# First full version: fused cross-attention and cosine/sine FFN block with hand-placed semaphores across five engines

A Trainium2 kernel in raw Bass, reviewed for correctness before it was run.

## The reference

~~~python
import numpy as np
import jax
import jax.numpy as jnp
def _softmax(x, axis=-1):
    return jax.nn.softmax(x, axis=axis)
def _gelu(x):
    return jax.nn.gelu(x, approximate=True)
def _silu(x):
    return jax.nn.silu(x)
def _sigmoid(x):
    return jax.nn.sigmoid(x)
def _layernorm(x, axis=-1, eps=1e-05):
    m = jnp.mean(x, axis=axis, keepdims=True)
    v = jnp.var(x, axis=axis, keepdims=True)
    return (x - m) / jnp.sqrt(v + eps)
def _scatter_add(tgt, idx, src, axis=0):
    return tgt.at[idx].add(src)
def _segment_sum(src, seg, n):
    return jax.ops.segment_sum(src, seg, n)
kernel_name = 'mk_xattn_ffn_d1_seqx_r2_90cb10'
def setup_inputs(seed: int=0):
    np.random.seed(seed)
    _w = jnp.asarray
    def _rec_inputs():
        import jax
        import jax.numpy as jnp
        _rk = jax.random.key(seed)
        x = 7.22e-05 + 1 * jax.random.normal(jax.random.fold_in(_rk, 1), (2, 2048, 512), jnp.float32)
        _lenS = 2048 - jax.random.randint(jax.random.fold_in(_rk, 7), (2,), 0, max(1, 2048 // 4) + 1, jnp.int32)
        _lenS2 = 77 - jax.random.randint(jax.random.fold_in(_rk, 8), (2,), 0, max(1, 77 // 4) + 1, jnp.int32)
        _ctx_1024P = jax.random.normal(jax.random.fold_in(_rk, 11), (2, 16, 512), jnp.float32)
        _ctx_1024c = jax.random.dirichlet(jax.random.fold_in(_rk, 511), 0.3 * jnp.ones((16,), jnp.float32), (2, 77))
        _ctx_1024t = jnp.einsum('bsk,bkd->bsd', _ctx_1024c, _ctx_1024P)
        _ctx_1024t = _ctx_1024t * jax.lax.rsqrt(jnp.mean(jnp.square(_ctx_1024t)) + 1e-12) * 0.953939
        ctx_1024 = 2.81802e-05 + 1.00001 * (_ctx_1024t + 0.3 * jax.random.normal(jax.random.fold_in(_rk, 611), (2, 77, 512), jnp.float32))
        _validS = jnp.arange(2048)[None, :] < _lenS[:, None]
        _validS2 = jnp.arange(77)[None, :] < _lenS2[:, None]
        _causal = jnp.tril(jnp.ones((2048, 2048), dtype=bool))
        mask_BxS2_bk0 = jnp.logical_not(jnp.broadcast_to(_validS2[:, :], (2, 77)))
        return (x, ctx_1024, mask_BxS2_bk0)
    x, ctx_1024, mask_BxS2_bk0 = _rec_inputs()
    def _L0_xattn_setup():
        import jax, jax.numpy as jnp
        import numpy as np
        B, LQ, LKV = (8, 512, 1024)
        QDIM, KDIM, HID = (512, 512, 512)
        key = jax.random.key(seed)
        ks = jax.random.split(key, 12)
        s = lambda d: 1.0 / np.sqrt(d)
        return {'query': jax.random.normal(ks[0], (B, LQ, QDIM), jnp.float32), 'key_value': jax.random.normal(ks[1], (B, LKV, KDIM), jnp.float32), 'key_mask': jax.random.randint(ks[2], (B, LKV), 0, 2).astype(bool), 'Wq': jax.random.uniform(ks[3], (QDIM, HID), jnp.float32, -s(QDIM), s(QDIM)), 'bq': jax.random.uniform(ks[4], (HID,), jnp.float32, -s(QDIM), s(QDIM)), 'Wk': jax.random.uniform(ks[5], (KDIM, HID), jnp.float32, -s(KDIM), s(KDIM)), 'bk': jax.random.uniform(ks[6], (HID,), jnp.float32, -s(KDIM), s(KDIM)), 'Wv': jax.random.uniform(ks[7], (KDIM, HID), jnp.float32, -s(KDIM), s(KDIM)), 'bv': jax.random.uniform(ks[8], (HID,), jnp.float32, -s(KDIM), s(KDIM)), 'Wo': jax.random.uniform(ks[9], (HID, QDIM), jnp.float32, -s(HID), s(HID)), 'bo': jax.random.uniform(ks[10], (QDIM,), jnp.float32, -s(HID), s(HID))}
    _L0_xattn_all = _L0_xattn_setup()
    _L0_xattn_in = {k: v for k, v in _L0_xattn_all.items() if k in ('Wq', 'bq', 'Wk', 'bk', 'Wv', 'bv', 'Wo', 'bo')}
    del _L0_xattn_all
    def _L0_ffn_setup():
        import jax, jax.numpy as jnp
        import numpy as np
        INPUT_SIZE = 512
        OUTPUT_SIZE = 512
        key = jax.random.key(seed)
        kx, kt, kp, ktn, kpn = jax.random.split(key, 5)
        x = jax.random.normal(kx, (8, 1024, INPUT_SIZE), dtype=jnp.float32)
        theta = jax.random.normal(kt, (INPUT_SIZE, OUTPUT_SIZE), dtype=jnp.float32) * 0.02
        phi = jax.random.normal(kp, (INPUT_SIZE, OUTPUT_SIZE), dtype=jnp.float32) * 0.02
        theta_noise = jax.random.normal(ktn, (INPUT_SIZE, OUTPUT_SIZE), dtype=jnp.float32) * 0.01
        phi_noise = jax.random.normal(kpn, (INPUT_SIZE, OUTPUT_SIZE), dtype=jnp.float32) * 0.01
        return {'x': x, 'theta': theta, 'phi': phi, 'theta_noise': theta_noise, 'phi_noise': phi_noise}
    _L0_ffn_all = _L0_ffn_setup()
    _L0_ffn_in = {k: v for k, v in _L0_ffn_all.items() if k in ('theta', 'phi', 'theta_noise', 'phi_noise')}
    del _L0_ffn_all
    return {'x': x, 'ctx_1024': ctx_1024, 'mask_BxS2_bk0': mask_BxS2_bk0, 'L0_xattn_Wq': _L0_xattn_in['Wq'], 'L0_xattn_bq': _L0_xattn_in['bq'], 'L0_xattn_Wk': _L0_xattn_in['Wk'], 'L0_xattn_bk': _L0_xattn_in['bk'], 'L0_xattn_Wv': _L0_xattn_in['Wv'], 'L0_xattn_bv': _L0_xattn_in['bv'], 'L0_xattn_Wo': _L0_xattn_in['Wo'], 'L0_xattn_bo': _L0_xattn_in['bo'], 'L0_ffn_theta': _L0_ffn_in['theta'], 'L0_ffn_phi': _L0_ffn_in['phi'], 'L0_ffn_theta_noise': _L0_ffn_in['theta_noise'], 'L0_ffn_phi_noise': _L0_ffn_in['phi_noise']}
def reference(x, ctx_1024, mask_BxS2_bk0, L0_xattn_Wq, L0_xattn_bq, L0_xattn_Wk, L0_xattn_bk, L0_xattn_Wv, L0_xattn_bv, L0_xattn_Wo, L0_xattn_bo, L0_ffn_theta, L0_ffn_phi, L0_ffn_theta_noise, L0_ffn_phi_noise):
    import jax
    import jax.numpy as jnp
    def _L0_xattn_ref(query, key_value, key_mask, Wq, bq, Wk, bk, Wv, bv, Wo, bo):
        import jax, jax.numpy as jnp
        import numpy as np
        B, LQ, LKV = (8, 512, 1024)
        QDIM, KDIM, HID = (512, 512, 512)
        Q = query @ Wq + bq
        K = key_value @ Wk + bk
        V = key_value @ Wv + bv
        hid = Q.shape[-1]
        scores = jnp.einsum('bqh,bkh->bqk', Q, K) / jnp.sqrt(jnp.float32(hid))
        scores = jnp.where(key_mask[:, None, :], scores, jnp.float32(-1000000000.0))
        attn = jax.nn.softmax(scores, axis=-1)
        context = jnp.einsum('bqk,bkh->bqh', attn, V)
        return context @ Wo + bo
    def _L0_ffn_ref(x, theta, phi, theta_noise, phi_noise):
        import jax, jax.numpy as jnp
        import numpy as np
        INPUT_SIZE = 512
        OUTPUT_SIZE = 512
        real = jnp.einsum('bti,io->bto', x, jnp.cos(theta + theta_noise))
        imag = jnp.einsum('bti,io->bto', x, jnp.sin(phi + phi_noise))
        return jnp.sqrt(real * real + imag * imag)
    x = x + _L0_xattn_ref(_layernorm(x, axis=-1), ctx_1024, mask_BxS2_bk0, L0_xattn_Wq, L0_xattn_bq, L0_xattn_Wk, L0_xattn_bk, L0_xattn_Wv, L0_xattn_bv, L0_xattn_Wo, L0_xattn_bo)
    x = x + _L0_ffn_ref(_layernorm(x, axis=-1), L0_ffn_theta, L0_ffn_phi, L0_ffn_theta_noise, L0_ffn_phi_noise)
    return x
_drawn_inputs = setup_inputs
def setup_inputs(seed=0):
    import zlib
    import numpy as np
    out = dict(_drawn_inputs(seed))
    spreads = {}
    factors = {'L0_xattn_bq': 45.396,
     'L0_xattn_bk': 64.0,
     'L0_xattn_bv': 3.979,
     'L0_ffn_theta': 8.0,
     'L0_ffn_theta_noise': 8.0}
    for name, (base, spread) in spreads.items():
        noise = np.random.default_rng([zlib.crc32(name.encode()), seed]).standard_normal(out[name].shape)
        drawn = base * np.exp(spread * noise) if base else spread * noise
        out[name] = jnp.asarray(drawn.astype(out[name].dtype))
    for name, factor in factors.items():
        out[name] = (out[name] * factor).astype(out[name].dtype)
    return out
~~~

## The kernel

A first version; none has passed the check yet.

The kernel computes layernorm, masked cross-attention over 77 keys, a residual, a second layernorm, the cos/sin feed-forward magnitude and a second residual, for eight groups of 512 rows. Wq, the K projection, the softmax scale and the layernorm mean are folded into `a_keys` and `c_keys`, and V, Wo and bo into `vw`, so each group needs only one score product and one attention product. The FFN uses split fp16 high and low halves with three products per chunk for near-fp32 accuracy. All engines are software-pipelined: the attention of group n+1 overlaps the FFN of group n, and counting semaphores order everything.

~~~python
import math
from contextlib import ExitStack
import numpy as np
import concourse.bass as bass
from concourse import mybir
F32 = mybir.dt.float32
F16 = mybir.dt.float16
U8 = mybir.dt.uint8
ALU = mybir.AluOpType
ACT = mybir.ActivationFunctionType
AX = mybir.AxisListType
P = 128
BATCH, SEQ, DIM, KEYS = 2, 2048, 512, 77
HID = DIM
CH = DIM // P
TILES = 4
ROWS = TILES * P
GROUPS = BATCH * SEQ // ROWS
BLOCKS = GROUPS // BATCH
KK = BATCH * KEYS
LN_EPS = 1e-5
MASKED = 1e9
SM_SCALE = 1.0 / math.sqrt(HID)
H_SCALE = 256.0
W_SCALE = 4096.0
UNSCALE = 1.0 / (H_SCALE * W_SCALE)
ROUND = 1.5 * 2.0 ** 23
TURN_HI = 6.28125
TURN_LO = 2.0 * math.pi - TURN_HI
SIN_MAX = 3.1415925
def build(nc, x, xT, ctxT, mask, Wk, WqT, Wv, Wo, bq, bk, bv, bo, theta, theta_noise, phi, phi_noise, out):
    with ExitStack() as ctx:
        def sb(name, shape, dt=F32):
            return ctx.enter_context(nc.sbuf_tensor(name, shape, dt))
        def bank(name):
            return ctx.enter_context(nc.psum_tensor(name, [P, DIM], F32))
        def sem(name):
            return ctx.enter_context(nc.semaphore(name))
        wk = sb("wk", [P, CH, HID])
        wqT = sb("wqT", [P, CH, DIM])
        wv = sb("wv", [P, CH, HID])
        wo = sb("wo", [P, CH, DIM])
        ctx_t = sb("ctx_t", [P, CH, KK])
        mask8 = sb("mask8", [P, KK], U8)
        bias_q = sb("bias_q", [P, CH])
        bias_k = sb("bias_k", [P, CH])
        bias_v = sb("bias_v", [P, CH])
        bo_rows = sb("bo_rows", [KEYS, DIM])
        angle_w = [sb(f"angle_w{i}", [P, CH * DIM]) for i in range(2)]
        angle_n = [sb(f"angle_n{i}", [P, CH * DIM]) for i in range(2)]
        turns = sb("turns", [P, CH * DIM])
        ones_mean = sb("ones_mean", [P, P])
        bq_cols = sb("bq_cols", [P, CH, P])
        kT = sb("kT", [P, CH, KK])
        vT = sb("vT", [P, CH, KK])
        a_raw = sb("a_raw", [P, CH, KK])
        a_mid = sb("a_mid", [P, CH, KK])
        a_keys = sb("a_keys", [P, CH, KK])
        keep = sb("keep", [P, KK])
        keep_off = sb("keep_off", [P, KK])
        c_mid = sb("c_mid", [P, KK])
        c_keys = sb("c_keys", [P, KK])
        vw = sb("vw", [KEYS, BATCH, DIM])
        w_hi = [sb(f"w_hi{i}", [P, CH, DIM], F16) for i in range(2)]
        w_lo = [sb(f"w_lo{i}", [P, CH, DIM], F16) for i in range(2)]
        ident = sb("ident", [P, P])
        minus_half = sb("minus_half", [P, TILES])
        xb = [sb(f"xb{i}", [P, TILES, DIM]) for i in range(2)]
        xTb = sb("xTb", [P, CH, ROWS])
        stats1 = sb("stats1", [P, TILES, 6])
        mv1 = sb("mv1", [P, TILES, 2])
        veps1 = sb("veps1", [P, TILES])
        rstd1 = sb("rstd1", [P, TILES])
        logits = sb("logits", [P, TILES, KEYS])
        shifted = sb("shifted", [P, TILES, KEYS])
        top = sb("top", [P, TILES])
        probs = sb("probs", [P, TILES, KEYS])
        total = sb("total", [P, TILES])
        inv_total = sb("inv_total", [P, TILES])
        probsT = sb("probsT", [KEYS, ROWS])
        x2 = [sb(f"x2_{i}", [P, TILES, DIM]) for i in range(2)]
        stats2 = sb("stats2", [P, TILES, 6])
        mv2 = sb("mv2", [P, TILES, 2])
        veps2 = sb("veps2", [P, TILES])
        rstd2 = sb("rstd2", [P, TILES])
        h = [sb(f"h{i}", [P, DIM]) for i in range(2)]
        hT_hi = [sb(f"hT_hi{j}", [P, CH, P], F16) for j in range(TILES)]
        hT_lo = [sb(f"hT_lo{j}", [P, CH, P], F16) for j in range(TILES)]
        sq_re = [sb(f"sq_re{i}", [P, DIM]) for i in range(2)]
        sq_im = [sb(f"sq_im{i}", [P, DIM]) for i in range(2)]
        power = sb("power", [P, TILES, DIM])
        root = sb("root", [P, TILES, DIM])
        result = sb("result", [P, TILES, DIM])
        re_bank = [bank("re0"), bank("re1")]
        im_bank = [bank("im0"), bank("im1")]
        score_bank = bank("score_bank")
        pT_bank = bank("pT_bank")
        att_bank = bank("att_bank")
        hT_bank = bank("hT_bank")
        prep = [re_bank[0], re_bank[1], im_bank[0], im_bank[1], score_bank, pT_bank, att_bank, hT_bank]
        ld_ctx, ld_wk, ld_wq, ld_wv, ld_wo = (sem(f"ld_{n}") for n in ("ctx", "wk", "wq", "wv", "wo"))
        ld_bq, ld_bk, ld_bv, ld_bo, ld_mask = (sem(f"ld_{n}") for n in ("bq", "bk", "bv", "bo", "mask"))
        ld_angle = [sem("ld_theta"), sem("ld_phi")]
        consts_made = sem("consts_made")
        v_consts = sem("v_consts")
        kT_mm, kT_ready = sem("kT_mm"), sem("kT_ready")
        a_mm, a_copied = sem("a_mm"), sem("a_copied")
        c_mm, mean_mm = sem("c_mm"), sem("mean_mm")
        a_centred, keys_ready = sem("a_centred"), sem("keys_ready")
        vT_mm, vT_ready = sem("vT_mm"), sem("vT_ready")
        vw_mm, vw_ready = sem("vw_mm"), sem("vw_ready")
        angle_step = sem("angle_step")
        angle_ready = sem("angle_ready")
        sine_made = sem("sine_made")
        w_hi_ready, w_ready = sem("w_hi_ready"), sem("w_ready")
        x_loaded, xT_loaded, stored = sem("x_loaded"), sem("xT_loaded"), sem("stored")
        stats1_made, mean1_made, eps1_added, rstd1_made = (sem(f"{n}") for n in ("stats1_made", "mean1_made", "eps1_added", "rstd1_made"))
        scores_mm, scores_read, top_found, shifted_made = (sem(f"{n}") for n in ("scores_mm", "scores_read", "top_found", "shifted_made"))
        probs_made, total_made, inv_total_made = sem("probs_made"), sem("total_made"), sem("inv_total_made")
        pT_mm, pT_copied = sem("pT_mm"), sem("pT_copied")
        att_mm, x2_made = sem("att_mm"), sem("x2_made")
        stats2_made, mean2_made, eps2_added, rstd2_made = (sem(f"{n}") for n in ("stats2_made", "mean2_made", "eps2_added", "rstd2_made"))
        h_made, hT_mm, hi_made, lo_made = sem("h_made"), sem("hT_mm"), sem("hi_made"), sem("lo_made")
        re_mm, im_mm, re_squared, im_squared, power_made = (sem(f"{n}") for n in ("re_mm", "im_mm", "re_squared", "im_squared", "power_made"))
        root_made, result_made = sem("root_made"), sem("result_made")
        LAST = GROUPS - 1
        block = ctx.enter_context(nc.Block())
        @block.sync
        def _(sp):
            def rows_of(dram, batch, blk):
                return dram[batch, blk]
            def load_x(n, batch, blk):
                sp.dma_start(xb[batch][:, :, :], x[batch, blk]).then_inc(x_loaded, 16)
            def load_xT(n, batch, blk):
                sp.dma_start(xTb[:, :, :], xT[batch, blk]).then_inc(xT_loaded, 16)
            sp.dma_start(ctx_t[:, :, :], ctxT).then_inc(ld_ctx, 16)
            sp.dma_start(wk[:, :, :], Wk).then_inc(ld_wk, 16)
            sp.dma_start(bias_k[:, :], bk).then_inc(ld_bk, 16)
            sp.dma_start(angle_w[0][:, :], theta).then_inc(ld_angle[0], 16)
            sp.dma_start(angle_n[0][:, :], theta_noise).then_inc(ld_angle[0], 16)
            sp.dma_start(bias_q[:, :], bq).then_inc(ld_bq, 16)
            sp.dma_start(mask8[:, :], mask).then_inc(ld_mask, 16)
            sp.dma_start(wqT[:, :, :], WqT).then_inc(ld_wq, 16)
            load_xT(0, 0, 0)
            load_x(0, 0, 0)
            sp.dma_start(bias_v[:, :], bv).then_inc(ld_bv, 16)
            sp.dma_start(bo_rows[:, :], bo).then_inc(ld_bo, 16)
            sp.dma_start(wv[:, :, :], Wv).then_inc(ld_wv, 16)
            sp.dma_start(wo[:, :, :], Wo).then_inc(ld_wo, 16)
            sp.dma_start(angle_w[1][:, :], phi).then_inc(ld_angle[1], 16)
            sp.dma_start(angle_n[1][:, :], phi_noise).then_inc(ld_angle[1], 16)
            sp.wait_ge(x_loaded, 16)
            load_x(1, 1, 0)
            sp.wait_ge(scores_mm, 1)
            load_xT(1, 1, 0)
            def step(n, batch, blk, load, store):
                if load:
                    sp.wait_ge(x2_made, TILES * (n + 1))
                    load_x(n + 2, batch, blk)
                    sp.wait_ge(scores_mm, n + 2)
                    load_xT(n + 2, batch, blk)
                if store:
                    sp.wait_ge(result_made, n)
                    sp.dma_start(out[1 - batch, blk - 1 - (1 - batch)], result[:, :, :]).then_inc(stored, 16)
            step(0, 0, 1, True, False)
            with sp.Fori(0, 2) as i:
                step(2 * i + 1, 1, i + 1, True, True)
                step(2 * i + 2, 0, i + 2, True, True)
            step(5, 1, 3, True, True)
            step(6, 0, 4, False, True)
            step(7, 1, 4, False, True)
            for j in range(TILES):
                sp.wait_ge(result_made, LAST + j + 1)
                sp.dma_start(out[1, BLOCKS - 1, :, j, :], result[:, j, :]).then_inc(stored, 16)
            sp.wait_ge(stored, 16 * (LAST + TILES))
        @block.gpsimd
        def _(pool):
            nc.gpsimd.memset(minus_half[:, :], -0.5)
            nc.gpsimd.memset(ident[:, :], 0.0).then_inc(consts_made, 1)
            pool.wait_ge(consts_made, 1)
            nc.gpsimd.affine_select(out=ident[:, :], in_=ident[:, :], compare_op=ALU.not_equal, fill=1.0,
                                    base=0, pattern=[[-1, P]], channel_multiplier=1).then_inc(consts_made, 1)
            def rstd_of_x(m):
                pool.wait_ge(mean1_made, m + 1)
                nc.gpsimd.tensor_scalar(veps1[:, :], mv1[:, :, 1], LN_EPS, None, ALU.add).then_inc(eps1_added, 1)
                pool.wait_ge(eps1_added, m + 1)
                nc.gpsimd.tensor_tensor(rstd1[:, :], veps1[:, :], minus_half[:, :], ALU.pow).then_inc(rstd1_made, 1)
            def rstd_of_x2(m, j):
                pool.wait_ge(mean2_made, TILES * m + j + 1)
                nc.gpsimd.tensor_scalar(veps2[:, j:j + 1], mv2[:, j, 1:2], LN_EPS, None, ALU.add).then_inc(eps2_added, 1)
                pool.wait_ge(eps2_added, TILES * m + j + 1)
                nc.gpsimd.tensor_tensor(rstd2[:, j:j + 1], veps2[:, j:j + 1], minus_half[:, 0:1], ALU.pow).then_inc(rstd2_made, 1)
            def step(m):
                rstd_of_x(m)
                for j in range(TILES):
                    rstd_of_x2(m, j)
            step(0)
            step(1)
            with pool.Fori(0, 3) as i:
                step(2 * i + 2)
                step(2 * i + 3)
        @block.tensor
        def _(pe):
            pe.wait_ge(ld_ctx, 16)
            pe.wait_ge(ld_wk, 16)
            for c in range(CH):
                for k in range(CH):
                    last = nc.tensor.matmul(prep[c][:, 0:KK], wk[:, k, P * c:P * c + P], ctx_t[:, k, :],
                                            start=(k == 0), stop=(k == CH - 1))
                last.then_inc(kT_mm, 1)
            pe.wait_ge(ld_wq, 16)
            pe.wait_ge(kT_ready, CH)
            for c in range(CH):
                for k in range(CH):
                    last = nc.tensor.matmul(prep[4 + c][:, 0:KK], wqT[:, k, P * c:P * c + P], kT[:, k, :],
                                            start=(k == 0), stop=(k == CH - 1))
                last.then_inc(a_mm, 1)
            pe.wait_ge(v_consts, 3)
            for k in range(CH):
                last = nc.tensor.matmul(prep[0][:, 0:KK], bq_cols[:, k, :], kT[:, k, :],
                                        start=(k == 0), stop=(k == CH - 1))
            last.then_inc(c_mm, 1)
            pe.wait_ge(a_copied, CH)
            for k in range(CH):
                last = nc.tensor.matmul(prep[1][:, 0:KK], ones_mean[:, :], a_raw[:, k, :],
                                        start=(k == 0), stop=(k == CH - 1))
            last.then_inc(mean_mm, 1)
            def scores(m, batch):
                pe.wait_ge(xT_loaded, 16 * (m + 1))
                if not isinstance(m, int) or m > 0:
                    pe.wait_ge(scores_read, m)
                for j in range(TILES):
                    for k in range(CH):
                        last = nc.tensor.matmul(score_bank[:, KEYS * j:KEYS * j + KEYS], xTb[:, k, P * j:P * j + P],
                                                a_keys[:, k, KEYS * batch:KEYS * batch + KEYS],
                                                start=(k == 0), stop=(k == CH - 1))
                last.then_inc(scores_mm, 1)
            def transpose_probs(m):
                pe.wait_ge(probs_made, m + 1)
                if not isinstance(m, int) or m > 0:
                    pe.wait_ge(pT_copied, m)
                for j in range(TILES):
                    last = nc.tensor.transpose(pT_bank[0:KEYS, P * j:P * j + P], probs[:, j, :], ident[:, :])
                last.then_inc(pT_mm, 1)
            def attend(m, batch, j):
                pe.wait_ge(pT_copied, m + 1)
                if j or not isinstance(m, int) or m > 0:
                    pe.wait_ge(x2_made, TILES * m + j)
                nc.tensor.matmul(att_bank[:, :], probsT[:, P * j:P * j + P], vw[:, batch, :],
                                 start=True, stop=True).then_inc(att_mm, 1)
            def transpose_h(m, j):
                pe.wait_ge(h_made, TILES * m + j + 1)
                if j or not isinstance(m, int) or m > 0:
                    pe.wait_ge(lo_made, TILES * m + j)
                for k in range(CH):
                    last = nc.tensor.transpose(hT_bank[:, P * k:P * k + P], h[j % 2][:, P * k:P * k + P], ident[:, :])
                last.then_inc(hT_mm, 1)
            def feed(n, j, part):
                bank_ = (re_bank, im_bank)[part][j % 2]
                pe.wait_ge(lo_made, TILES * n + j + 1)
                if j >= 2 or not isinstance(n, int) or n > 0:
                    pe.wait_ge((re_squared, im_squared)[part], TILES * n + j - 1)
                for k in range(CH):
                    nc.tensor.matmul(bank_[:, :], hT_hi[j][:, k, :], w_hi[part][:, k, :], start=(k == 0), stop=False)
                    nc.tensor.matmul(bank_[:, :], hT_hi[j][:, k, :], w_lo[part][:, k, :], start=False, stop=False)
                    last = nc.tensor.matmul(bank_[:, :], hT_lo[j][:, k, :], w_hi[part][:, k, :],
                                            start=False, stop=(k == CH - 1))
                last.then_inc((re_mm, im_mm)[part], 1)
            pe.wait_ge(keys_ready, 2)
            scores(0, 0)
            pe.wait_ge(ld_wv, 16)
            for c in range(CH):
                bank_ = prep[2 + c] if c < 2 else prep[3 + c]
                for k in range(CH):
                    last = nc.tensor.matmul(bank_[:, 0:KK], wv[:, k, P * c:P * c + P], ctx_t[:, k, :],
                                            start=(k == 0), stop=(k == CH - 1))
                last.then_inc(vT_mm, 1)
            pe.wait_ge(ld_wo, 16)
            pe.wait_ge(vT_ready, CH)
            pe.wait_ge(keys_ready, 2)
            for b in range(BATCH):
                for k in range(CH):
                    last = nc.tensor.matmul(prep[b][0:KEYS, :], vT[:, k, KEYS * b:KEYS * b + KEYS], wo[:, k, :],
                                            start=(k == 0), stop=(k == CH - 1))
                last.then_inc(vw_mm, 1)
            pe.wait_ge(consts_made, 2)
            transpose_probs(0)
            pe.wait_ge(vw_ready, BATCH)
            attend(0, 0, 0)
            attend(0, 0, 1)
            attend(0, 0, 2)
            transpose_h(0, 0)
            attend(0, 0, 3)
            transpose_h(0, 1)
            transpose_h(0, 2)
            def step(n, batch):
                scores(n + 1, batch)
                transpose_h(n, 3)
                feed(n, 0, 0)
                feed(n, 0, 1)
                transpose_probs(n + 1)
                feed(n, 1, 0)
                attend(n + 1, batch, 0)
                feed(n, 1, 1)
                attend(n + 1, batch, 1)
                feed(n, 2, 0)
                attend(n + 1, batch, 2)
                feed(n, 2, 1)
                attend(n + 1, batch, 3)
                transpose_h(n + 1, 0)
                feed(n, 3, 0)
                transpose_h(n + 1, 1)
                feed(n, 3, 1)
                transpose_h(n + 1, 2)
            scores(1, 1)
            transpose_h(0, 3)
            pe.wait_ge(w_ready, 2)
            feed(0, 0, 0)
            feed(0, 0, 1)
            transpose_probs(1)
            feed(0, 1, 0)
            attend(1, 1, 0)
            feed(0, 1, 1)
            attend(1, 1, 1)
            feed(0, 2, 0)
            attend(1, 1, 2)
            feed(0, 2, 1)
            attend(1, 1, 3)
            transpose_h(1, 0)
            feed(0, 3, 0)
            transpose_h(1, 1)
            feed(0, 3, 1)
            transpose_h(1, 2)
            with pe.Fori(0, 3) as i:
                step(2 * i + 1, 0)
                step(2 * i + 2, 1)
            transpose_h(LAST, 3)
            for j in range(TILES):
                feed(LAST, j, 0)
                feed(LAST, j, 1)
        @block.scalar
        def _(act):
            act.wait_ge(ld_bk, 16)
            for c in range(CH):
                act.wait_ge(kT_mm, c + 1)
                nc.scalar.activation(kT[:, c, :], prep[c][:, 0:KK], ACT.Identity,
                                     bias=bias_k[:, c:c + 1]).then_inc(kT_ready, 1)
            for c in range(CH):
                act.wait_ge(a_mm, c + 1)
                nc.scalar.activation(a_raw[:, c, :], prep[4 + c][:, 0:KK], ACT.Copy, scale=SM_SCALE).then_inc(a_copied, 1)
            def sine(part):
                act.wait_ge(angle_ready, part + 1)
                nc.scalar.activation(angle_n[part][:, :], angle_w[part][:, :], ACT.Sin).then_inc(sine_made, 1)
                act.wait_ge(sine_made, part + 1)
                nc.scalar.activation(w_hi[part][:, :, :], angle_n[part][:, :].rearrange("p (c d) -> p c d", c=CH),
                                     ACT.Copy, scale=W_SCALE).then_inc(w_hi_ready, 1)
            def exps(m):
                act.wait_ge(shifted_made, m + 1)
                if not isinstance(m, int) or m > 0:
                    act.wait_ge(pT_mm, m)
                    act.wait_ge(total_made, m)
                nc.scalar.activation(probs[:, :, :], shifted[:, :, :], ACT.Exp).then_inc(probs_made, 1)
            def copy_pT(m):
                act.wait_ge(pT_mm, m + 1)
                if not isinstance(m, int) or m > 0:
                    act.wait_ge(att_mm, TILES * m)
                nc.scalar.activation(probsT[:, :], pT_bank[0:KEYS, :], ACT.Copy).then_inc(pT_copied, 1)
            def high_half(m, j):
                act.wait_ge(hT_mm, TILES * m + j + 1)
                if not isinstance(m, int) or m > 0:
                    act.wait_ge(im_mm, TILES * (m - 1) + j + 1)
                nc.scalar.activation(hT_hi[j][:, :, :], hT_bank[:, :].rearrange("p (c r) -> p c r", c=CH),
                                     ACT.Copy, scale=H_SCALE).then_inc(hi_made, 1)
            def square(n, j, part):
                act.wait_ge((re_mm, im_mm)[part], TILES * n + j + 1)
                if j >= 2 or not isinstance(n, int) or n > 0:
                    act.wait_ge(power_made, TILES * n + j - 1)
                nc.scalar.activation((sq_re, sq_im)[part][j % 2][:, :], (re_bank, im_bank)[part][j % 2][:, :],
                                     ACT.Square, scale=UNSCALE).then_inc((re_squared, im_squared)[part], 1)
            def roots(n):
                act.wait_ge(power_made, TILES * (n + 1))
                if not isinstance(n, int) or n > 0:
                    act.wait_ge(result_made, n)
                nc.scalar.activation(root[:, :, :], power[:, :, :], ACT.Sqrt).then_inc(root_made, 1)
            sine(0)
            exps(0)
            act.wait_ge(ld_bv, 16)
            for c in range(CH):
                bank_ = prep[2 + c] if c < 2 else prep[3 + c]
                act.wait_ge(vT_mm, c + 1)
                nc.scalar.activation(vT[:, c, :], bank_[:, 0:KK], ACT.Identity,
                                     bias=bias_v[:, c:c + 1]).then_inc(vT_ready, 1)
            sine(1)
            copy_pT(0)
            high_half(0, 0)
            high_half(0, 1)
            def step(n, first):
                if not first:
                    square(n - 1, 3, 1)
                high_half(n, 2)
                if not first:
                    roots(n - 1)
                high_half(n, 3)
                exps(n + 1)
                square(n, 0, 0)
                square(n, 0, 1)
                copy_pT(n + 1)
                square(n, 1, 0)
                square(n, 1, 1)
                square(n, 2, 0)
                square(n, 2, 1)
                high_half(n + 1, 0)
                square(n, 3, 0)
                high_half(n + 1, 1)
            step(0, True)
            with act.Fori(0, 3) as i:
                step(2 * i + 1, False)
                step(2 * i + 2, False)
            square(LAST - 1, 3, 1)
            high_half(LAST, 2)
            roots(LAST - 1)
            high_half(LAST, 3)
            for j in range(TILES):
                square(LAST, j, 0)
                square(LAST, j, 1)
                act.wait_ge(power_made, TILES * LAST + j + 1)
                act.wait_ge(result_made, LAST)
                nc.scalar.activation(root[:, j, :], power[:, j, :], ACT.Sqrt).then_inc(root_made, 1)
        @block.vector
        def _(dve):
            nc.vector.memset(ones_mean[:, :], 1.0 / DIM).then_inc(v_consts, 1)
            nc.vector.memset(bq_cols[:, :, :], SM_SCALE).then_inc(v_consts, 1)
            dve.wait_ge(ld_bq, 16)
            dve.wait_ge(v_consts, 2)
            nc.vector.tensor_tensor(bq_cols[:, :, :], bq_cols[:, :, :],
                                    bias_q[:, :].unsqueeze(2).to_broadcast([P, CH, P]), ALU.mult).then_inc(v_consts, 1)
            dve.wait_ge(ld_mask, 16)
            nc.vector.tensor_copy(keep[:, :], mask8[:, :]).then_inc(v_consts, 1)
            dve.wait_ge(v_consts, 4)
            nc.vector.tensor_scalar(keep_off[:, :], keep[:, :], MASKED, -MASKED, ALU.mult, ALU.add).then_inc(v_consts, 1)
            def reduce_angle(part):
                w, noise, k = angle_w[part], angle_n[part], turns
                base = 5 * part
                dve.wait_ge(ld_angle[part], 32)
                nc.vector.scalar_tensor_tensor(out=w[:, :], in0=w[:, :], scalar=(0.5 * math.pi, 0.0)[part],
                                               in1=noise[:, :], op0=ALU.add, op1=ALU.add).then_inc(angle_step, 1)
                dve.wait_ge(angle_step, base + 1)
                nc.vector.tensor_scalar(k[:, :], w[:, :], 1.0 / (2.0 * math.pi), ROUND, ALU.mult, ALU.add).then_inc(angle_step, 1)
                dve.wait_ge(angle_step, base + 2)
                nc.vector.tensor_scalar(k[:, :], k[:, :], ROUND, None, ALU.subtract).then_inc(angle_step, 1)
                dve.wait_ge(angle_step, base + 3)
                nc.vector.scalar_tensor_tensor(out=w[:, :], in0=k[:, :], scalar=-TURN_HI, in1=w[:, :],
                                               op0=ALU.mult, op1=ALU.add).then_inc(angle_step, 1)
                dve.wait_ge(angle_step, base + 4)
                nc.vector.scalar_tensor_tensor(out=w[:, :], in0=k[:, :], scalar=-TURN_LO, in1=w[:, :],
                                               op0=ALU.mult, op1=ALU.add).then_inc(angle_step, 1)
                dve.wait_ge(angle_step, base + 5)
                nc.vector.tensor_scalar(w[:, :], w[:, :], SIN_MAX, -SIN_MAX, ALU.min, ALU.max).then_inc(angle_ready, 1)
            def low_half_of_sine(part):
                dve.wait_ge(w_hi_ready, part + 1)
                nc.vector.scalar_tensor_tensor(
                    out=w_lo[part][:, :, :].rearrange("p c d -> p (c d)"), in0=angle_n[part][:, :], scalar=W_SCALE,
                    in1=w_hi[part][:, :, :].rearrange("p c d -> p (c d)"),
                    op0=ALU.mult, op1=ALU.subtract).then_inc(w_ready, 1)
            def stats_of_x(m, b):
                dve.wait_ge(x_loaded, 16 * (m + 1))
                if not isinstance(m, int) or m > 0:
                    dve.wait_ge(mean1_made, m)
                for j in range(TILES):
                    last = nc.vector.bn_stats(stats1[:, j, :], xb[b][:, j, :])
                last.then_inc(stats1_made, 1)
                dve.wait_ge(stats1_made, m + 1)
                if not isinstance(m, int) or m > 0:
                    dve.wait_ge(rstd1_made, m)
                for j in range(TILES):
                    last = nc.vector.bn_aggr(mv1[:, j, :], stats1[:, j, :])
                last.then_inc(mean1_made, 1)
            def softmax_shift(m, b):
                dve.wait_ge(scores_mm, m + 1)
                dve.wait_ge(rstd1_made, m + 1)
                if not isinstance(m, int) or m > 0:
                    dve.wait_ge(shifted_made, m)
                for j in range(TILES):
                    last = nc.vector.scalar_tensor_tensor(
                        out=logits[:, j, :], in0=score_bank[:, KEYS * j:KEYS * j + KEYS], scalar=rstd1[:, j:j + 1],
                        in1=c_keys[:, KEYS * b:KEYS * b + KEYS], op0=ALU.mult, op1=ALU.add)
                last.then_inc(scores_read, 1)
                dve.wait_ge(scores_read, m + 1)
                nc.vector.tensor_reduce(top[:, :], logits[:, :, :], AX.X, ALU.max).then_inc(top_found, 1)
                dve.wait_ge(top_found, m + 1)
                if not isinstance(m, int) or m > 0:
                    dve.wait_ge(probs_made, m)
                nc.vector.tensor_tensor(shifted[:, :, :], logits[:, :, :],
                                        top[:, :].unsqueeze(2).to_broadcast([P, TILES, KEYS]),
                                        ALU.subtract).then_inc(shifted_made, 1)
            def softmax_total(m):
                dve.wait_ge(probs_made, m + 1)
                if not isinstance(m, int) or m > 0:
                    dve.wait_ge(inv_total_made, m)
                nc.vector.tensor_reduce(total[:, :], probs[:, :, :], AX.X, ALU.add).then_inc(total_made, 1)
                dve.wait_ge(total_made, m + 1)
                if not isinstance(m, int) or m > 0:
                    dve.wait_ge(x2_made, TILES * m)
                nc.vector.reciprocal(inv_total[:, :], total[:, :]).then_inc(inv_total_made, 1)
            def residual(m, b, j):
                dve.wait_ge(att_mm, TILES * m + j + 1)
                dve.wait_ge(inv_total_made, m + 1)
                if not isinstance(m, int) or m > 1:
                    dve.wait_ge(result_made, m - 1)
                nc.vector.scalar_tensor_tensor(out=x2[b][:, j, :], in0=att_bank[:, :], scalar=inv_total[:, j:j + 1],
                                               in1=xb[b][:, j, :], op0=ALU.mult, op1=ALU.add).then_inc(x2_made, 1)
                dve.wait_ge(x2_made, TILES * m + j + 1)
                if not isinstance(m, int) or m > 0:
                    dve.wait_ge(mean2_made, TILES * (m - 1) + j + 1)
                nc.vector.bn_stats(stats2[:, j, :], x2[b][:, j, :]).then_inc(stats2_made, 1)
            def mean_of_x2(m, j):
                dve.wait_ge(stats2_made, TILES * m + j + 1)
                if not isinstance(m, int) or m > 0:
                    dve.wait_ge(h_made, TILES * (m - 1) + j + 1)
                    dve.wait_ge(rstd2_made, TILES * (m - 1) + j + 1)
                nc.vector.bn_aggr(mv2[:, j, :], stats2[:, j, :]).then_inc(mean2_made, 1)
            def normalise(m, b, j):
                dve.wait_ge(rstd2_made, TILES * m + j + 1)
                if j >= 2 or not isinstance(m, int) or m > 0:
                    dve.wait_ge(hT_mm, TILES * m + j - 1)
                nc.vector.tensor_scalar(h[j % 2][:, :], x2[b][:, j, :], mv2[:, j, 0:1], rstd2[:, j:j + 1],
                                        ALU.subtract, ALU.mult).then_inc(h_made, 1)
            def low_half(m, j):
                dve.wait_ge(hi_made, TILES * m + j + 1)
                if not isinstance(m, int) or m > 0:
                    dve.wait_ge(im_mm, TILES * (m - 1) + j + 1)
                nc.vector.scalar_tensor_tensor(out=hT_lo[j][:, :, :].rearrange("p c r -> p (c r)"), in0=hT_bank[:, :],
                                               scalar=H_SCALE, in1=hT_hi[j][:, :, :].rearrange("p c r -> p (c r)"),
                                               op0=ALU.mult, op1=ALU.subtract).then_inc(lo_made, 1)
            def add_squares(n, j):
                dve.wait_ge(re_squared, TILES * n + j + 1)
                dve.wait_ge(im_squared, TILES * n + j + 1)
                if not isinstance(n, int) or n > 0:
                    dve.wait_ge(root_made, n)
                nc.vector.tensor_tensor(power[:, j, :], sq_re[j % 2][:, :], sq_im[j % 2][:, :],
                                        ALU.add).then_inc(power_made, 1)
            def finish(n, b):
                dve.wait_ge(root_made, n + 1)
                if not isinstance(n, int) or n > 0:
                    dve.wait_ge(stored, 16 * n)
                nc.vector.tensor_tensor(result[:, :, :], x2[b][:, :, :], root[:, :, :], ALU.add).then_inc(result_made, 1)
            reduce_angle(0)
            dve.wait_ge(mean_mm, 1)
            nc.vector.tensor_tensor(a_mid[:, :, :], a_raw[:, :, :],
                                    prep[1][:, 0:KK].unsqueeze(1).to_broadcast([P, CH, KK]),
                                    ALU.subtract).then_inc(a_centred, 1)
            dve.wait_ge(c_mm, 1)
            nc.vector.tensor_tensor(c_mid[:, :], prep[0][:, 0:KK], keep[:, :], ALU.mult).then_inc(a_centred, 1)
            dve.wait_ge(a_centred, 2)
            nc.vector.tensor_tensor(a_keys[:, :, :], a_mid[:, :, :],
                                    keep[:, :].unsqueeze(1).to_broadcast([P, CH, KK]), ALU.mult).then_inc(keys_ready, 1)
            dve.wait_ge(v_consts, 5)
            nc.vector.tensor_tensor(c_keys[:, :], c_mid[:, :], keep_off[:, :], ALU.add).then_inc(keys_ready, 1)
            dve.wait_ge(keys_ready, 2)
            stats_of_x(0, 0)
            softmax_shift(0, 0)
            low_half_of_sine(0)
            softmax_total(0)
            reduce_angle(1)
            dve.wait_ge(ld_bo, 16)
            for b in range(BATCH):
                dve.wait_ge(vw_mm, b + 1)
                nc.vector.tensor_tensor(vw[:, b, :], prep[b][0:KEYS, :], bo_rows[:, :], ALU.add).then_inc(vw_ready, 1)
            residual(0, 0, 0)
            mean_of_x2(0, 0)
            residual(0, 0, 1)
            normalise(0, 0, 0)
            mean_of_x2(0, 1)
            residual(0, 0, 2)
            normalise(0, 0, 1)
            mean_of_x2(0, 2)
            low_half(0, 0)
            residual(0, 0, 3)
            normalise(0, 0, 2)
            mean_of_x2(0, 3)
            low_half(0, 1)
            normalise(0, 0, 3)
            low_half_of_sine(1)
            def step(n, b, first):
                m, a = n + 1, 1 - b
                stats_of_x(m, a)
                if not first:
                    add_squares(n - 1, 3)
                low_half(n, 2)
                softmax_shift(m, a)
                if not first:
                    finish(n - 1, a)
                low_half(n, 3)
                softmax_total(m)
                add_squares(n, 0)
                residual(m, a, 0)
                mean_of_x2(m, 0)
                add_squares(n, 1)
                residual(m, a, 1)
                normalise(m, a, 0)
                mean_of_x2(m, 1)
                residual(m, a, 2)
                normalise(m, a, 1)
                mean_of_x2(m, 2)
                add_squares(n, 2)
                residual(m, a, 3)
                normalise(m, a, 2)
                mean_of_x2(m, 3)
                low_half(m, 0)
                normalise(m, a, 3)
                low_half(m, 1)
            step(0, 0, True)
            with dve.Fori(0, 3) as i:
                step(2 * i + 1, 1, False)
                step(2 * i + 2, 0, False)
            add_squares(LAST - 1, 3)
            low_half(LAST, 2)
            finish(LAST - 1, 0)
            low_half(LAST, 3)
            for j in range(TILES):
                add_squares(LAST, j)
                dve.wait_ge(root_made, LAST + j + 1)
                dve.wait_ge(stored, 16 * LAST)
                nc.vector.tensor_tensor(result[:, j, :], x2[1][:, j, :], root[:, j, :], ALU.add).then_inc(result_made, 1)
def kernel(x, ctx_1024, mask_BxS2_bk0, L0_xattn_Wq, L0_xattn_bq, L0_xattn_Wk, L0_xattn_bk, L0_xattn_Wv, L0_xattn_bv,
           L0_xattn_Wo, L0_xattn_bo, L0_ffn_theta, L0_ffn_phi, L0_ffn_theta_noise, L0_ffn_phi_noise):
    import concourse.bacc as bacc
    from concourse.bass_utils import run_bass_kernel_spmd
    def cols(w):
        w = np.asarray(w)
        return np.ascontiguousarray(w.reshape(CH, P, -1).transpose(1, 0, 2))
    rows = np.asarray(x).reshape(BATCH, BLOCKS, TILES, P, DIM)
    arrays = {
        "x": np.ascontiguousarray(rows.transpose(0, 1, 3, 2, 4)),
        "xT": np.ascontiguousarray(np.asarray(x).reshape(BATCH, BLOCKS, ROWS, CH, P).transpose(0, 1, 4, 3, 2)),
        "ctxT": cols(np.asarray(ctx_1024).reshape(KK, DIM).T),
        "mask": np.ascontiguousarray(np.broadcast_to(np.asarray(mask_BxS2_bk0).reshape(1, KK), (P, KK))).view(np.uint8),
        "Wk": cols(L0_xattn_Wk),
        "WqT": cols(np.asarray(L0_xattn_Wq).T),
        "Wv": cols(L0_xattn_Wv),
        "Wo": cols(L0_xattn_Wo),
        "bq": np.ascontiguousarray(np.asarray(L0_xattn_bq).reshape(CH, P).T),
        "bk": np.ascontiguousarray(np.asarray(L0_xattn_bk).reshape(CH, P).T),
        "bv": np.ascontiguousarray(np.asarray(L0_xattn_bv).reshape(CH, P).T),
        "bo": np.ascontiguousarray(np.broadcast_to(np.asarray(L0_xattn_bo).reshape(1, DIM), (KEYS, DIM))),
        "theta": cols(L0_ffn_theta).reshape(P, CH * DIM),
        "theta_noise": cols(L0_ffn_theta_noise).reshape(P, CH * DIM),
        "phi": cols(L0_ffn_phi).reshape(P, CH * DIM),
        "phi_noise": cols(L0_ffn_phi_noise).reshape(P, CH * DIM),
    }
    nc = bacc.Bacc("TRN2", target_bir_lowering=False, num_devices=1)
    args = {k: nc.dram_tensor(f"in_{k}", a.shape, mybir.dt.from_np(a.dtype), kind="ExternalInput").ap()
            for k, a in arrays.items()}
    out = nc.dram_tensor("out_rows", (BATCH, BLOCKS, P, TILES, DIM), F32, kind="ExternalOutput").ap()
    build(nc, **args, out=out)
    r = run_bass_kernel_spmd(nc, [{f"in_{k}": a for k, a in arrays.items()}], core_ids=[0])
    got = np.asarray(r.results[0]["out_rows"])
    return np.ascontiguousarray(got.transpose(0, 1, 3, 2, 4)).reshape(BATCH, SEQ, DIM)
~~~

## The check

The check is the build for the chip, then a run in the instruction-level simulator with its race detector on. The run must end, and the outputs must be finite and agree with the reference within bounds. The ways it can end:

A. it passes
B. a data race: two accesses to the same memory (SBUF, PSUM or DRAM) that nothing orders, a PSUM bank conflict among them
C. a semaphore race: a wait that different increments can meet, or an increment or clear that is not ordered with a wait and can change what the wait sees
D. deadlock or hang: instructions wait on each other for ever, whether the build finds the cycle, the simulator stops, or the run times out
E. NaN or inf turns up in an output or on the way
F. wrong values: finite, but they differ from the reference by more than the check allows
G. a read of memory that was never written or still holds another tile's data, or an access out of bounds
H. the build refuses the kernel: no space, an operand or instruction that the hardware rules do not allow, or a check of the builder such as low-precision accumulation
I. the chip stops the program with an error

## The review, before the run

**Space.** SBUF adds up to about 209,250 bytes per partition against about 212,800 usable. Eight [128, 512] fp32 banks fill PSUM exactly. There are 64 semaphores. All fit.

**Setup banks.** `prep` aliases the working banks.
- kT (banks 0–3) is released by `kT_ready`, and a (banks 4–7) by `a_copied`.
- c and mean (banks 0 and 1) are released by `keys_ready` 2.
- vT (banks 2, 3, 5, 6) is released by `vT_ready`, and vw (banks 0, 1) by `vw_ready`.
- Each wait precedes the next PE write. Safe.

**Steady PSUM.**
- `scores` waits `scores_read`, `transpose_probs` waits `pT_copied`, and `attend` waits `x2_made` 4m+j.
- `transpose_h` waits `lo_made` 4m+j, so both the ACT and the DVE readers of `hT_bank` are done.
- `feed` waits the squared count 4n+j-1, which is the previous user of the same parity bank.
- Score groups share one bank but run one after another. Safe.

**SBUF reuse.**
- `h[j % 2]` is guarded by `hT_mm` 4m+j-1, and `hT_hi[j]` by `im_mm`.
- `sq_*` is guarded by `power_made` 4n+j-1, `power` by `root_made`, and `root` by `result_made`.
- `x2[b]` is guarded by `result_made` m-1, and `result` by `stored` 16n.
- Same-engine read-after-write and write-after-read pairs also carry waits. Pool's `veps` and `rstd` are closed through `mean1_made` and `mean2_made`. Safe.

**Deadlock.** One general step was walked across PE, ACT, DVE and Pool, then the prologue and the tail. Each wait is fed by earlier work. Loops cover groups 1–6 on PE, ACT and DVE, and 2–7 on Pool. `stored` ends at 16·11 = 176, as awaited.

**Indices.** Group m is batch m%2, block m//2. Loads and the store index `blk - 1 - (1 - batch)` match for n = 1..7.

**Numerics.** Centring `a` reproduces the layernorm mean term. The mask's true entries are kept, as in the reference. Angles are clamped inside ±pi. fp16 values stay below about 4096, with low halves added. No concern.

**DMA semaphores.** The Trainium skill's DMA page says that two DMAs in flight on one semaphore let a threshold be met by a mixture of their increments, and asks for one semaphore per in-flight slot.
- `ld_angle` receives two loads but is only awaited at the total of 32. Safe.
- `xT_loaded`: `load_xT(n + 2)` follows `sp.wait_ge(scores_mm, n + 2)`. PE reached that only after `xT_loaded` 16(n+2). Only one load is in flight. Safe.
- `stored`: store n needs `result_made` n+1, which DVE gives only after `stored` 16n. Safe.
- `x_loaded`: the prologue has `sp.wait_ge(x_loaded, 16)` before `load_x(1, 1, 0)`. In `step`, however, the guard is `sp.wait_ge(x2_made, TILES * (n + 1))`, followed by `load_x(n + 2, batch, blk)`.

The `x_loaded` case with n = 0:
- `x2_made` 4 comes from `residual(0, 0, 3)`. By then DVE has waited only `x_loaded` 16, in `stats_of_x(0, 0)`.
- `stats_of_x(1, 1)`, with its wait for 32, stands later, at the head of DVE `step(0, 0, True)`.
- Nothing on PE, ACT, Pool or SP observes load 1 either.
- SP may therefore issue load 2 with load 1 outstanding. Sixteen increments drawn from both can lift the count from 16 to 32 while part of `xb[1]` is missing.

The gap repeats every trip. `result_made` n at the end of `step(n)` proves only that load n+1 landed, and load n+2 is then the outstanding one when n+3 is issued. The `xb` buffer itself is correctly guarded against overwriting; only the counter is ambiguous. In simulated time load 1 finishes far earlier, so values would be right, but an ordering-based detector should object. A semaphore per `xb` slot, or a wait for `x_loaded` 16(n+2) before the load, would close it.

**Least trust:** the `x_loaded` count between SP's `step` and `stats_of_x`. Second: Pool's `tensor_tensor` with `ALU.pow`, and register-valued waits, which the builder must accept.

Chances: A 0.30, B 0.07, C 0.47, D 0.03, E 0.02, F 0.03, G 0.01, H 0.06, I 0.01.

Forecast: C.

## The result

The version failed with a semaphore race.

~~~text
SemaphoreRace: DVE (I-1479) waits for semaphore $131 x_loaded >= 32, which can be met by SP (I-69) (incremented it to 32) and also by SP (I-73) (incremented it to 48): on hardware the wait may pass after either.
~~~

## The repair

A later version passed the same check. Against the failing version:

~~~diff
--- before.py
+++ after.py
@@ -65,6 +65,7 @@
         w_lo = [sb(f"w_lo{i}", [P, CH, DIM], F16) for i in range(2)]
         ident = sb("ident", [P, P])
         minus_half = sb("minus_half", [P, TILES])
+        eps = sb("eps", [P, TILES])
         xb = [sb(f"xb{i}", [P, TILES, DIM]) for i in range(2)]
         xTb = sb("xTb", [P, CH, ROWS])
         stats1 = sb("stats1", [P, TILES, 6])
@@ -113,7 +114,8 @@
         angle_ready = sem("angle_ready")
         sine_made = sem("sine_made")
         w_hi_ready, w_ready = sem("w_hi_ready"), sem("w_ready")
-        x_loaded, xT_loaded, stored = sem("x_loaded"), sem("xT_loaded"), sem("stored")
+        x_loaded = [sem("x_loaded0"), sem("x_loaded1")]
+        xT_loaded, stored = sem("xT_loaded"), sem("stored")
         stats1_made, mean1_made, eps1_added, rstd1_made = (sem(f"{n}") for n in ("stats1_made", "mean1_made", "eps1_added", "rstd1_made"))
         scores_mm, scores_read, top_found, shifted_made = (sem(f"{n}") for n in ("scores_mm", "scores_read", "top_found", "shifted_made"))
         probs_made, total_made, inv_total_made = sem("probs_made"), sem("total_made"), sem("inv_total_made")
@@ -127,11 +129,9 @@
         block = ctx.enter_context(nc.Block())
         @block.sync
         def _(sp):
-            def rows_of(dram, batch, blk):
-                return dram[batch, blk]
-            def load_x(n, batch, blk):
-                sp.dma_start(xb[batch][:, :, :], x[batch, blk]).then_inc(x_loaded, 16)
-            def load_xT(n, batch, blk):
+            def load_x(batch, blk):
+                sp.dma_start(xb[batch][:, :, :], x[batch, blk]).then_inc(x_loaded[batch], 16)
+            def load_xT(batch, blk):
                 sp.dma_start(xTb[:, :, :], xT[batch, blk]).then_inc(xT_loaded, 16)
             sp.dma_start(ctx_t[:, :, :], ctxT).then_inc(ld_ctx, 16)
             sp.dma_start(wk[:, :, :], Wk).then_inc(ld_wk, 16)
@@ -141,24 +141,23 @@
             sp.dma_start(bias_q[:, :], bq).then_inc(ld_bq, 16)
             sp.dma_start(mask8[:, :], mask).then_inc(ld_mask, 16)
             sp.dma_start(wqT[:, :, :], WqT).then_inc(ld_wq, 16)
-            load_xT(0, 0, 0)
-            load_x(0, 0, 0)
+            load_xT(0, 0)
+            load_x(0, 0)
             sp.dma_start(bias_v[:, :], bv).then_inc(ld_bv, 16)
             sp.dma_start(bo_rows[:, :], bo).then_inc(ld_bo, 16)
             sp.dma_start(wv[:, :, :], Wv).then_inc(ld_wv, 16)
             sp.dma_start(wo[:, :, :], Wo).then_inc(ld_wo, 16)
             sp.dma_start(angle_w[1][:, :], phi).then_inc(ld_angle[1], 16)
             sp.dma_start(angle_n[1][:, :], phi_noise).then_inc(ld_angle[1], 16)
-            sp.wait_ge(x_loaded, 16)
-            load_x(1, 1, 0)
+            load_x(1, 0)
             sp.wait_ge(scores_mm, 1)
-            load_xT(1, 1, 0)
+            load_xT(1, 0)
             def step(n, batch, blk, load, store):
                 if load:
                     sp.wait_ge(x2_made, TILES * (n + 1))
-                    load_x(n + 2, batch, blk)
+                    load_x(batch, blk)
                     sp.wait_ge(scores_mm, n + 2)
-                    load_xT(n + 2, batch, blk)
+                    load_xT(batch, blk)
                 if store:
                     sp.wait_ge(result_made, n)
                     sp.dma_start(out[1 - batch, blk - 1 - (1 - batch)], result[:, :, :]).then_inc(stored, 16)
@@ -176,18 +175,19 @@
         @block.gpsimd
         def _(pool):
             nc.gpsimd.memset(minus_half[:, :], -0.5)
+            nc.gpsimd.memset(eps[:, :], LN_EPS)
             nc.gpsimd.memset(ident[:, :], 0.0).then_inc(consts_made, 1)
             pool.wait_ge(consts_made, 1)
             nc.gpsimd.affine_select(out=ident[:, :], in_=ident[:, :], compare_op=ALU.not_equal, fill=1.0,
                                     base=0, pattern=[[-1, P]], channel_multiplier=1).then_inc(consts_made, 1)
             def rstd_of_x(m):
                 pool.wait_ge(mean1_made, m + 1)
-                nc.gpsimd.tensor_scalar(veps1[:, :], mv1[:, :, 1], LN_EPS, None, ALU.add).then_inc(eps1_added, 1)
+                nc.gpsimd.tensor_tensor(veps1[:, :], mv1[:, :, 1], eps[:, :], ALU.add).then_inc(eps1_added, 1)
                 pool.wait_ge(eps1_added, m + 1)
                 nc.gpsimd.tensor_tensor(rstd1[:, :], veps1[:, :], minus_half[:, :], ALU.pow).then_inc(rstd1_made, 1)
             def rstd_of_x2(m, j):
                 pool.wait_ge(mean2_made, TILES * m + j + 1)
-                nc.gpsimd.tensor_scalar(veps2[:, j:j + 1], mv2[:, j, 1:2], LN_EPS, None, ALU.add).then_inc(eps2_added, 1)
+                nc.gpsimd.tensor_tensor(veps2[:, j:j + 1], mv2[:, j, 1:2], eps[:, 0:1], ALU.add).then_inc(eps2_added, 1)
                 pool.wait_ge(eps2_added, TILES * m + j + 1)
                 nc.gpsimd.tensor_tensor(rstd2[:, j:j + 1], veps2[:, j:j + 1], minus_half[:, 0:1], ALU.pow).then_inc(rstd2_made, 1)
             def step(m):
@@ -462,16 +462,12 @@
                     out=w_lo[part][:, :, :].rearrange("p c d -> p (c d)"), in0=angle_n[part][:, :], scalar=W_SCALE,
                     in1=w_hi[part][:, :, :].rearrange("p c d -> p (c d)"),
                     op0=ALU.mult, op1=ALU.subtract).then_inc(w_ready, 1)
-            def stats_of_x(m, b):
-                dve.wait_ge(x_loaded, 16 * (m + 1))
-                if not isinstance(m, int) or m > 0:
-                    dve.wait_ge(mean1_made, m)
+            def stats_of_x(b, blk):
+                dve.wait_ge(x_loaded[b], 16 * (blk + 1))
                 for j in range(TILES):
                     last = nc.vector.bn_stats(stats1[:, j, :], xb[b][:, j, :])
                 last.then_inc(stats1_made, 1)
-                dve.wait_ge(stats1_made, m + 1)
-                if not isinstance(m, int) or m > 0:
-                    dve.wait_ge(rstd1_made, m)
+            def mean_of_x(m):
                 for j in range(TILES):
                     last = nc.vector.bn_aggr(mv1[:, j, :], stats1[:, j, :])
                 last.then_inc(mean1_made, 1)
@@ -510,14 +506,10 @@
                 nc.vector.scalar_tensor_tensor(out=x2[b][:, j, :], in0=att_bank[:, :], scalar=inv_total[:, j:j + 1],
                                                in1=xb[b][:, j, :], op0=ALU.mult, op1=ALU.add).then_inc(x2_made, 1)
                 dve.wait_ge(x2_made, TILES * m + j + 1)
-                if not isinstance(m, int) or m > 0:
-                    dve.wait_ge(mean2_made, TILES * (m - 1) + j + 1)
                 nc.vector.bn_stats(stats2[:, j, :], x2[b][:, j, :]).then_inc(stats2_made, 1)
+            def stats_ready(m, j):
+                dve.wait_ge(stats2_made, TILES * m + j + 1)
             def mean_of_x2(m, j):
-                dve.wait_ge(stats2_made, TILES * m + j + 1)
-                if not isinstance(m, int) or m > 0:
-                    dve.wait_ge(h_made, TILES * (m - 1) + j + 1)
-                    dve.wait_ge(rstd2_made, TILES * (m - 1) + j + 1)
                 nc.vector.bn_aggr(mv2[:, j, :], stats2[:, j, :]).then_inc(mean2_made, 1)
             def normalise(m, b, j):
                 dve.wait_ge(rstd2_made, TILES * m + j + 1)
@@ -558,6 +550,8 @@
             nc.vector.tensor_tensor(c_keys[:, :], c_mid[:, :], keep_off[:, :], ALU.add).then_inc(keys_ready, 1)
             dve.wait_ge(keys_ready, 2)
             stats_of_x(0, 0)
+            dve.wait_ge(stats1_made, 1)
+            mean_of_x(0)
             softmax_shift(0, 0)
             low_half_of_sine(0)
             softmax_total(0)
@@ -567,25 +561,31 @@
                 dve.wait_ge(vw_mm, b + 1)
                 nc.vector.tensor_tensor(vw[:, b, :], prep[b][0:KEYS, :], bo_rows[:, :], ALU.add).then_inc(vw_ready, 1)
             residual(0, 0, 0)
+            stats_ready(0, 0)
             mean_of_x2(0, 0)
             residual(0, 0, 1)
+            stats_ready(0, 1)
             normalise(0, 0, 0)
             mean_of_x2(0, 1)
             residual(0, 0, 2)
+            stats_ready(0, 2)
             normalise(0, 0, 1)
             mean_of_x2(0, 2)
             low_half(0, 0)
             residual(0, 0, 3)
+            stats_ready(0, 3)
             normalise(0, 0, 2)
             mean_of_x2(0, 3)
             low_half(0, 1)
             normalise(0, 0, 3)
             low_half_of_sine(1)
-            def step(n, b, first):
+            def step(n, b, blk, first):
                 m, a = n + 1, 1 - b
-                stats_of_x(m, a)
+                stats_of_x(a, blk)
+                dve.wait_ge(stats1_made, m + 1)
                 if not first:
                     add_squares(n - 1, 3)
+                mean_of_x(m)
                 low_half(n, 2)
                 softmax_shift(m, a)
                 if not first:
@@ -594,25 +594,29 @@
                 softmax_total(m)
                 add_squares(n, 0)
                 residual(m, a, 0)
+                stats_ready(m, 0)
+                add_squares(n, 1)
                 mean_of_x2(m, 0)
-                add_squares(n, 1)
                 residual(m, a, 1)
+                stats_ready(m, 1)
                 normalise(m, a, 0)
                 mean_of_x2(m, 1)
                 residual(m, a, 2)
+                stats_ready(m, 2)
                 normalise(m, a, 1)
                 mean_of_x2(m, 2)
                 add_squares(n, 2)
                 residual(m, a, 3)
+                stats_ready(m, 3)
                 normalise(m, a, 2)
                 mean_of_x2(m, 3)
                 low_half(m, 0)
                 normalise(m, a, 3)
                 low_half(m, 1)
-            step(0, 0, True)
+            step(0, 0, 0, True)
             with dve.Fori(0, 3) as i:
-                step(2 * i + 1, 1, False)
-                step(2 * i + 2, 0, False)
+                step(2 * i + 1, 1, i + 1, False)
+                step(2 * i + 2, 0, i + 1, False)
             add_squares(LAST - 1, 3)
             low_half(LAST, 2)
             finish(LAST - 1, 0)
@@ -634,7 +638,7 @@
         "x": np.ascontiguousarray(rows.transpose(0, 1, 3, 2, 4)),
         "xT": np.ascontiguousarray(np.asarray(x).reshape(BATCH, BLOCKS, ROWS, CH, P).transpose(0, 1, 4, 3, 2)),
         "ctxT": cols(np.asarray(ctx_1024).reshape(KK, DIM).T),
-        "mask": np.ascontiguousarray(np.broadcast_to(np.asarray(mask_BxS2_bk0).reshape(1, KK), (P, KK))).view(np.uint8),
+        "mask": np.ascontiguousarray(np.broadcast_to(np.asarray(mask_BxS2_bk0).reshape(1, KK), (P, KK))),
         "Wk": cols(L0_xattn_Wk),
         "WqT": cols(np.asarray(L0_xattn_Wq).T),
         "Wv": cols(L0_xattn_Wv),
~~~

## Why

**The fault.** Every load of x counts on one semaphore, whichever buffer it fills: `sp.dma_start(xb[batch][:, :, :], x[batch, blk]).then_inc(x_loaded, 16)`. The reader waits for a total, `dve.wait_ge(x_loaded, 16 * (m + 1))`. That total names load m only if load m+1 cannot add to the count before load m has landed.

**Tying the message to the code.** Only `load_x` increments `x_loaded`, by 16 each time. The step from 16 to 32 is therefore the second load, `load_x(1, 1, 0)`, reported as I-69. The step from 32 to 48 is the third, issued by SP's `step(0, 0, 1, True, False)`, reported as I-73. A wait for 32 needs 16(m+1) = 32, so m = 1. This is `stats_of_x(m, a)` at the head of DVE's `step(0, 0, True)`, reported as I-1479.

**Order of events.**
1. SP issues load 1 after `sp.wait_ge(x_loaded, 16)` and waits no more for it.
2. SP issues load 2 after `sp.wait_ge(x2_made, TILES * (n + 1))`. With n = 0 that is `x2_made` 4.
3. `x2_made` reaches 4 at `residual(0, 0, 3)`. In DVE code order this stands before `step(0, 0, True)`, so DVE has so far waited only for `x_loaded` 16.

Nothing makes load 1 complete before load 2 is issued. Both can be in flight, and the wait for 32 can be met with the help of either. The same holds in later trips. SP issues load n+3 on `x2_made` 4(n+2), which DVE gives in its `step(n)`, while the wait for load n+2 opens DVE's `step(n+1)`.

The wait for `x2_made` does protect the contents of `xb`: the old reader of the slot has finished. It leaves the counter ambiguous.

**The repair.** These lines remove the fault:
- `x_loaded = [sem("x_loaded0"), sem("x_loaded1")]`
- `.then_inc(x_loaded[batch], 16)`
- `dve.wait_ge(x_loaded[b], 16 * (blk + 1))`, with the `blk` argument passed through DVE's `step`

Each slot now has at most one load in flight. Load 2 fills `xb[0]` and needs `x2_made` 4, which DVE gives after passing `x_loaded[0]` 16. Load 3 fills `xb[1]` and needs `x2_made` 8, which comes after `x_loaded[1]` 16. Each slot gets four loads, and the last waits are for 64. This is a cure, because a real order now separates the increments on each semaphore.

Dropping `sp.wait_ge(x_loaded, 16)` follows from the split: loads 0 and 1 no longer share a counter.

**Lines with no part in it.** None of these touches the ambiguous count:
- the `eps` tile and Pool's change from `tensor_scalar` to `tensor_tensor`;
- the mask without `.view(np.uint8)`;
- the split into `mean_of_x` and `stats_ready`, and the moved `add_squares(n, 1)`;
- the dropped waits. For example, the old wait for `mean1_made` m is implied by `dve.wait_ge(rstd1_made, m + 1)` in the preceding group's `softmax_shift`.

**Not settled.** The repair was run only as a whole; the semaphore split alone is not run. Whether the failing version would have met a second failure, for instance over Pool's `tensor_scalar` or the mask's dtype, is not shown. Nor is it shown whether its values were right.

## On a chip

It could do harm on a chip. The Trainium skill's DMA page says that two DMAs in flight on one semaphore can let a wait pass before the earlier one has fully landed, and reports stale partitions seen on trn2; here DVE would read parts of `xb[1]` that load 1 had not yet written. That needs one DMA engine to lag on load 1 until load 2 is adding to the count, and no chip run of this kernel is shown.

## The review in hindsight

The review chose C and named the semaphore, the wait and the two loads that the tool reported. The deciding step was to treat each DMA semaphore separately and ask who has observed the previous load before the next is issued: "`x2_made` 4 comes from `residual(0, 0, 3)`. By then DVE has waited only `x_loaded` 16".

Setting `x_loaded` beside `xT_loaded` and `stored` sharpened it. Apart from the last three stores, which only SP's final wait for 176 counts, those two are guarded by events that lie downstream of the matching wait on the previous DMA, while `x2_made` 4(n+1) lies downstream only of the load before that one. The review also kept the sound overwrite guard on `xb` apart from the unsound count.

Its first remedy, a semaphore per `xb` slot, is what the repair does. Its second, an SP wait for `x_loaded` 16(n+2), is not run. It would take the form of the existing `sp.wait_ge(x_loaded, 16)`, and the report names the wait for 32 rather than SP's or DVE's wait for 16, which only hints that the checker accepts such a guard. The remark that simulated values would be right is also unconfirmed, since only the race was reported.

## What to carry to other kernels

When a double-buffered load counts on a single semaphore, find for each issue the event that lets it start, and check that this event lies after someone's wait on the previous load of the same semaphore. A guard that proves the buffer free to overwrite does not prove the count unambiguous. One semaphore per buffer slot, as the Trainium skill's DMA page advises, can make the overwrite guard serve both purposes; check that the slot's reader waited on that slot's load before that guard is met.
